# Attention stage start-up: PSUM bank assignment for the first projections, and pairwise maximum reductions over the early score slots

A Trainium2 kernel in raw Bass, reviewed for correctness before it was run.

## The reference

~~~python
import numpy as np
import jax
import jax.numpy as jnp
def _softmax(x, axis=-1):
    return jax.nn.softmax(x, axis=axis)
def _gelu(x):
    return jax.nn.gelu(x, approximate=True)
def _silu(x):
    return jax.nn.silu(x)
def _sigmoid(x):
    return jax.nn.sigmoid(x)
def _layernorm(x, axis=-1, eps=1e-05):
    m = jnp.mean(x, axis=axis, keepdims=True)
    v = jnp.var(x, axis=axis, keepdims=True)
    return (x - m) / jnp.sqrt(v + eps)
def _scatter_add(tgt, idx, src, axis=0):
    return tgt.at[idx].add(src)
def _segment_sum(src, seg, n):
    return jax.ops.segment_sum(src, seg, n)
kernel_name = 'mk_xattn_ffn_d2_seqx_r8_b82d88'
def setup_inputs(seed: int=0):
    np.random.seed(seed)
    _w = jnp.asarray
    def _rec_inputs():
        import jax
        import jax.numpy as jnp
        _rk = jax.random.key(seed)
        x = 0.002226 + 0.9996 * jax.random.normal(jax.random.fold_in(_rk, 1), (1, 1024, 128), jnp.float32)
        _lenS = 1024 - jax.random.randint(jax.random.fold_in(_rk, 7), (1,), 0, max(1, 1024 // 4) + 1, jnp.int32)
        _lenS2 = 6404 - jax.random.randint(jax.random.fold_in(_rk, 8), (1,), 0, max(1, 6404 // 4) + 1, jnp.int32)
        _ctx_1024P = jax.random.normal(jax.random.fold_in(_rk, 11), (1, 16, 128), jnp.float32)
        _ctx_1024c = jax.random.dirichlet(jax.random.fold_in(_rk, 511), 0.3 * jnp.ones((16,), jnp.float32), (1, 6404))
        _ctx_1024t = jnp.einsum('bsk,bkd->bsd', _ctx_1024c, _ctx_1024P)
        _ctx_1024t = _ctx_1024t * jax.lax.rsqrt(jnp.mean(jnp.square(_ctx_1024t)) + 1e-12) * 0.953939
        ctx_1024 = -0.000125008 + 0.999885 * (_ctx_1024t + 0.3 * jax.random.normal(jax.random.fold_in(_rk, 611), (1, 6404, 128), jnp.float32))
        return (x, ctx_1024)
    x, ctx_1024 = _rec_inputs()
    def _L0_xattn_setup():
        import jax, jax.numpy as jnp
        import numpy as np
        EPS = 1e-05
        def layer_norm(x, g, b):
            mu = jnp.mean(x, axis=-1, keepdims=True)
            var = jnp.var(x, axis=-1, keepdims=True)
            return (x - mu) * jax.lax.rsqrt(var + EPS) * g + b
        key = jax.random.key(seed)
        ks = jax.random.split(key, 8)
        dim, heads, dim_head = (128, 16, 64)
        inner = heads * dim_head
        b, n, m = (8, 512, 64)
        s = dim ** (-0.5)
        return {'x': jax.random.normal(ks[0], (b, n, dim), jnp.float32), 'latents': jax.random.normal(ks[1], (b, m, dim), jnp.float32), 'ln_m_g': jnp.ones((dim,), jnp.float32), 'ln_m_b': jnp.zeros((dim,), jnp.float32), 'ln_l_g': jnp.ones((dim,), jnp.float32), 'ln_l_b': jnp.zeros((dim,), jnp.float32), 'Wq': jax.random.normal(ks[2], (dim, inner), jnp.float32) * s, 'Wkv': jax.random.normal(ks[3], (dim, 2 * inner), jnp.float32) * s, 'Wout': jax.random.normal(ks[4], (inner, dim), jnp.float32) * s}
    _L0_xattn_all = _L0_xattn_setup()
    _L0_xattn_in = {k: v for k, v in _L0_xattn_all.items() if k in ('ln_m_g', 'ln_m_b', 'ln_l_g', 'ln_l_b', 'Wq', 'Wkv', 'Wout')}
    del _L0_xattn_all
    def _L0_ffn_setup():
        import jax, jax.numpy as jnp
        import numpy as np
        DM = 128
        NEXPERTS = 32
        EXPERTSETS = 4
        EXPERTSIZE = 32
        BATCH, SEQ = (4, 256)
        key = jax.random.key(seed)
        k0, k1, k2, k3 = jax.random.split(key, 4)
        scale = 0.02
        x = jax.random.normal(k0, (BATCH, SEQ, DM), jnp.float32)
        controller = jax.random.normal(k1, (DM, NEXPERTS, EXPERTSETS), jnp.float32) * scale
        f1 = jax.random.normal(k2, (DM, NEXPERTS, EXPERTSETS, EXPERTSIZE), jnp.float32) * scale
        bias = jnp.zeros((NEXPERTS, EXPERTSETS, EXPERTSIZE), jnp.float32)
        f2 = jax.random.normal(k3, (NEXPERTS, EXPERTSETS, EXPERTSIZE, DM), jnp.float32) * scale
        return {'x': x, 'controller': controller, 'f1': f1, 'bias': bias, 'f2': f2}
    _L0_ffn_all = _L0_ffn_setup()
    _L0_ffn_in = {k: v for k, v in _L0_ffn_all.items() if k in ('controller', 'f1', 'bias', 'f2')}
    del _L0_ffn_all
    def _L1_xattn_setup():
        import jax, jax.numpy as jnp
        import numpy as np
        B, C_LEN, Q_LEN, D = (8, 256, 64, 128)
        key = jax.random.key(seed)
        ks = jax.random.split(key, 10)
        scale = 1.0 / np.sqrt(D)
        return {'c': jax.random.normal(ks[0], (B, C_LEN, D), dtype=jnp.float32), 'q': jax.random.normal(ks[1], (B, Q_LEN, D), dtype=jnp.float32), 'w_cq': jax.random.normal(ks[2], (D,), dtype=jnp.float32) * scale, 'b_cq': jax.random.normal(ks[3], (), dtype=jnp.float32) * scale, 'w_c': jax.random.normal(ks[4], (D,), dtype=jnp.float32) * scale, 'b_c': jax.random.normal(ks[5], (), dtype=jnp.float32) * scale, 'w_q': jax.random.normal(ks[6], (D,), dtype=jnp.float32) * scale, 'b_q': jax.random.normal(ks[7], (), dtype=jnp.float32) * scale, 'W_l': jax.random.normal(ks[8], (D, 4 * D), dtype=jnp.float32) * (1.0 / np.sqrt(4 * D)), 'b_l': jax.random.normal(ks[9], (D,), dtype=jnp.float32) * (1.0 / np.sqrt(4 * D))}
    _L1_xattn_all = _L1_xattn_setup()
    _L1_xattn_in = {k: v for k, v in _L1_xattn_all.items() if k in ('w_cq', 'b_cq', 'w_c', 'b_c', 'w_q', 'b_q', 'W_l', 'b_l')}
    del _L1_xattn_all
    def _L1_ffn_setup():
        import jax, jax.numpy as jnp
        import numpy as np
        DM, NEXPERTS, SETS, ESIZE = (128, 32, 4, 32)
        B, S = (2, 1024)
        key = jax.random.key(seed)
        ks = jax.random.split(key, 7)
        sc = 0.02
        return {'x': jax.random.normal(ks[0], (B, S, DM), jnp.float32), 'Wc': jax.random.normal(ks[1], (DM, NEXPERTS, SETS), jnp.float32) * sc, 'bc': jax.random.normal(ks[2], (NEXPERTS, SETS), jnp.float32) * sc, 'W1': jax.random.normal(ks[3], (NEXPERTS, SETS, DM, ESIZE), jnp.float32) * sc, 'b1': jax.random.normal(ks[4], (NEXPERTS, SETS, ESIZE), jnp.float32) * sc, 'W2': jax.random.normal(ks[5], (NEXPERTS, SETS, DM, ESIZE), jnp.float32) * sc, 'b2': jax.random.normal(ks[6], (NEXPERTS, SETS, DM), jnp.float32) * sc}
    _L1_ffn_all = _L1_ffn_setup()
    _L1_ffn_in = {k: v for k, v in _L1_ffn_all.items() if k in ('Wc', 'bc', 'W1', 'b1', 'W2', 'b2')}
    del _L1_ffn_all
    return {'x': x, 'ctx_1024': ctx_1024, 'L0_xattn_ln_m_g': _L0_xattn_in['ln_m_g'], 'L0_xattn_ln_m_b': _L0_xattn_in['ln_m_b'], 'L0_xattn_ln_l_g': _L0_xattn_in['ln_l_g'], 'L0_xattn_ln_l_b': _L0_xattn_in['ln_l_b'], 'L0_xattn_Wq': _L0_xattn_in['Wq'], 'L0_xattn_Wkv': _L0_xattn_in['Wkv'], 'L0_xattn_Wout': _L0_xattn_in['Wout'], 'L0_ffn_controller': _L0_ffn_in['controller'], 'L0_ffn_f1': _L0_ffn_in['f1'], 'L0_ffn_bias': _L0_ffn_in['bias'], 'L0_ffn_f2': _L0_ffn_in['f2'], 'L1_xattn_w_cq': _L1_xattn_in['w_cq'], 'L1_xattn_b_cq': _L1_xattn_in['b_cq'], 'L1_xattn_w_c': _L1_xattn_in['w_c'], 'L1_xattn_b_c': _L1_xattn_in['b_c'], 'L1_xattn_w_q': _L1_xattn_in['w_q'], 'L1_xattn_b_q': _L1_xattn_in['b_q'], 'L1_xattn_W_l': _L1_xattn_in['W_l'], 'L1_xattn_b_l': _L1_xattn_in['b_l'], 'L1_ffn_Wc': _L1_ffn_in['Wc'], 'L1_ffn_bc': _L1_ffn_in['bc'], 'L1_ffn_W1': _L1_ffn_in['W1'], 'L1_ffn_b1': _L1_ffn_in['b1'], 'L1_ffn_W2': _L1_ffn_in['W2'], 'L1_ffn_b2': _L1_ffn_in['b2']}
def reference(x, ctx_1024, L0_xattn_ln_m_g, L0_xattn_ln_m_b, L0_xattn_ln_l_g, L0_xattn_ln_l_b, L0_xattn_Wq, L0_xattn_Wkv, L0_xattn_Wout, L0_ffn_controller, L0_ffn_f1, L0_ffn_bias, L0_ffn_f2, L1_xattn_w_cq, L1_xattn_b_cq, L1_xattn_w_c, L1_xattn_b_c, L1_xattn_w_q, L1_xattn_b_q, L1_xattn_W_l, L1_xattn_b_l, L1_ffn_Wc, L1_ffn_bc, L1_ffn_W1, L1_ffn_b1, L1_ffn_W2, L1_ffn_b2):
    import jax
    import jax.numpy as jnp
    def _L0_xattn_ref(x, latents, ln_m_g, ln_m_b, ln_l_g, ln_l_b, Wq, Wkv, Wout):
        import jax, jax.numpy as jnp
        import numpy as np
        EPS = 1e-05
        def layer_norm(x, g, b):
            mu = jnp.mean(x, axis=-1, keepdims=True)
            var = jnp.var(x, axis=-1, keepdims=True)
            return (x - mu) * jax.lax.rsqrt(var + EPS) * g + b
        heads, dim_head = (16, 64)
        scale = dim_head ** (-0.5)
        x = layer_norm(x, ln_m_g, ln_m_b)
        lat = layer_norm(latents, ln_l_g, ln_l_b)
        b, m, _ = lat.shape
        q = lat @ Wq
        kv_input = jnp.concatenate([x, lat], axis=1)
        kv = kv_input @ Wkv
        k, v = jnp.split(kv, 2, axis=-1)
        def split_heads(t):
            return t.reshape(t.shape[0], t.shape[1], heads, dim_head).transpose(0, 2, 1, 3)
        q, k, v = (split_heads(q), split_heads(k), split_heads(v))
        dots = jnp.einsum('bhid,bhjd->bhij', q, k) * scale
        attn = jax.nn.softmax(dots, axis=-1)
        out = jnp.einsum('bhij,bhjd->bhid', attn, v)
        out = out.transpose(0, 2, 1, 3).reshape(b, m, heads * dim_head)
        return out @ Wout
    def _L0_ffn_ref(x, controller, f1, bias, f2):
        import jax, jax.numpy as jnp
        import numpy as np
        DM = 128
        NEXPERTS = 32
        EXPERTSETS = 4
        EXPERTSIZE = 32
        BATCH, SEQ = (4, 256)
        B, L, d = x.shape
        t = controller.shape[1]
        g = L // t
        grouped = x.reshape(B, g, t, d)
        logits = jnp.einsum('bgtd,des->bgtes', grouped, controller)
        tie = jnp.linspace(0.0, 1e-06, t, dtype=logits.dtype).reshape(t, 1, 1)
        logits = logits + tie
        perm = (logits == jnp.max(logits, axis=-3, keepdims=True)).astype(x.dtype)
        perm = jax.lax.stop_gradient(perm)
        dispatched = jnp.einsum('bgtd,bgtes->bgesd', grouped, perm)
        inner = jax.nn.relu(jnp.einsum('bgesd,desf->bgesf', dispatched, f1) + bias)
        intermediate = jnp.einsum('bgesf,esfd->bgesd', inner, f2)
        out = jnp.einsum('bgesd,bgtes->bgtd', intermediate, perm)
        return out.reshape(B, L, d)
    def _L1_xattn_ref(c, q, w_cq, b_cq, w_c, b_c, w_q, b_q, W_l, b_l):
        import jax, jax.numpy as jnp
        import numpy as np
        B, C_LEN, Q_LEN, D = (8, 256, 64, 128)
        cq = jnp.einsum('bcd,bqd,d->bcq', c, q, w_cq) + b_cq
        s = (c @ w_c + b_c)[:, :, None] + (q @ w_q + b_q)[:, None, :] + cq
        a = jax.nn.softmax(s, axis=2)
        c2q_att = jnp.einsum('bcq,bqd->bcd', a, q)
        b_att = jax.nn.softmax(jnp.max(s, axis=2), axis=1)
        q2c_att = jnp.einsum('bc,bcd->bd', b_att, c)[:, None, :]
        x = jnp.concatenate([c, c2q_att, c * c2q_att, c * q2c_att], axis=-1)
        z = x @ W_l.T + b_l
        return z
    def _L1_ffn_ref(x, Wc, bc, W1, b1, W2, b2):
        import jax, jax.numpy as jnp
        import numpy as np
        DM, NEXPERTS, SETS, ESIZE = (128, 32, 4, 32)
        B, S = (2, 1024)
        b, s, d = x.shape
        g = Wc.shape[1]
        grouped = x.reshape(b, s // g, g, d)
        logits = jnp.einsum('bntd,des->bntes', grouped, Wc) + bc
        tie = jnp.linspace(0.0, 1e-06, g, dtype=x.dtype).reshape(-1, 1, 1)
        logits = logits + tie
        perm = (logits == jnp.max(logits, axis=-3, keepdims=True)).astype(x.dtype)
        permuted = jnp.einsum('bntd,bntes->bnesd', grouped, perm)
        inner = jax.nn.relu(jnp.einsum('bnesd,esdf->bnesf', permuted, W1) + b1)
        result_permuted = jnp.einsum('bnesf,esdf->bnesd', inner, W2) + b2
        result = jnp.einsum('bnesd,bntes->bntd', result_permuted, perm)
        return result.reshape(b, s, d)
    x = x + _L0_xattn_ref(ctx_1024, _layernorm(x, axis=-1), L0_xattn_ln_m_g, L0_xattn_ln_m_b, L0_xattn_ln_l_g, L0_xattn_ln_l_b, L0_xattn_Wq, L0_xattn_Wkv, L0_xattn_Wout)
    x = x + _L0_ffn_ref(_layernorm(x, axis=-1), L0_ffn_controller, L0_ffn_f1, L0_ffn_bias, L0_ffn_f2)
    x = x + _L1_xattn_ref(_layernorm(x, axis=-1), ctx_1024, L1_xattn_w_cq, L1_xattn_b_cq, L1_xattn_w_c, L1_xattn_b_c, L1_xattn_w_q, L1_xattn_b_q, L1_xattn_W_l, L1_xattn_b_l)
    x = x + _L1_ffn_ref(_layernorm(x, axis=-1), L1_ffn_Wc, L1_ffn_bc, L1_ffn_W1, L1_ffn_b1, L1_ffn_W2, L1_ffn_b2)
    return x
_drawn_inputs = setup_inputs
def setup_inputs(seed=0):
    import zlib
    import numpy as np
    out = dict(_drawn_inputs(seed))
    spreads = {'L0_xattn_ln_m_g': (1.0, 0.2),
     'L0_xattn_ln_m_b': (0.0, 0.1),
     'L0_xattn_ln_l_g': (1.0, 0.2),
     'L0_xattn_ln_l_b': (0.0, 0.1),
     'L0_ffn_bias': (0.0, 0.8)}
    factors = {'L0_ffn_f1': 3.155,
     'L1_xattn_w_c': 4.903,
     'L1_ffn_W1': 3.681,
     'L1_ffn_b1': 8.0,
     'L1_ffn_W2': 3.024,
     'L1_ffn_b2': 2.793}
    for name, (base, spread) in spreads.items():
        noise = np.random.default_rng([zlib.crc32(name.encode()), seed]).standard_normal(out[name].shape)
        drawn = base * np.exp(spread * noise) if base else spread * noise
        out[name] = jnp.asarray(drawn.astype(out[name].dtype))
    for name, factor in factors.items():
        out[name] = (out[name] * factor).astype(out[name].dtype)
    return out
~~~

## The kernel before

This version passed the check below.

Parts that the change does not touch are left out, as marked.

~~~python
import itertools
import struct
from contextlib import ExitStack
import concourse.bass as bass
from concourse import mybir
F32 = mybir.dt.float32
F16 = mybir.dt.float16
BF16 = mybir.dt.bfloat16
ALU = mybir.AluOpType
ACT = mybir.ActivationFunctionType
AX = mybir.AxisListType
P = 128
TOKENS, CONTEXT, D = 1024, 6404, 128
TOKEN_TILES = TOKENS // P
CTX_TILES = CONTEXT // P
CTX_ROWS = CTX_TILES * P
TAIL = CONTEXT - CTX_ROWS
EPS = 1e-5
HEADS, DH = 16, 64
INNER = HEADS * DH
KEYS = CONTEXT + TOKENS
FULL_TILES = CTX_TILES + TOKEN_TILES
KEY_TILES = FULL_TILES + 1
LATENT_COL = CTX_TILES * P
BANK = 512
K_CHUNKS = -(-KEYS // BANK)
VCOLS = 2 * DH + 1
HALF = TOKENS // 2
PAIRS = FULL_TILES // 2
UNITS = 2 * (PAIRS + 1)
SCALE = DH ** -0.5
LIFT = 6.931471805599453 / SCALE
EXPERTS, SETS, ESIZE = 32, 4, 32
ES = EXPERTS * SETS
GROUP = EXPERTS
GROUPS = TOKENS // GROUP
TIE_STEP = 1e-6 / (GROUP - 1)
# ... lines 38 to 46 left out
class Scope(ExitStack):
# ... lines 48 to 51 left out
    def sb(self, name, shape, dtype=F32):
        return self.enter_context(self.nc.sbuf_tensor(f"{self.name}_{name}", shape, dtype))
    def ps(self, name, shape, dtype=F32):
        return self.enter_context(self.nc.psum_tensor(f"{self.name}_{name}", shape, dtype))
    def sem(self, name):
        sem = self.nc.alloc_semaphore(name=f"{self.name}_{name}")
# ... lines 58 to 102 left out
def stage_prepare(nc, pers, A):
    sc = Scope(nc, "prep", pers.whole)
    with sc:
# ... lines 106 to 111 left out
        NF = 4
        full = sc.sb("full", [P, NF, BANK])
        T = [pers.banks[:, n, :] for n in range(NF)]
# ... lines 115 to 118 left out
        CL = 5
        PER = CTX_TILES // CL
# ... lines 121 to 141 left out
        def _(act):
            for n, v in enumerate((A["ln_m_g"], A["ln_m_b"], A["ln_l_g"], A["ln_l_b"])):
                act.dma_start(gains[:, n:n + 1], column(v)).then_inc(g_in, 16)
            act.dma_start(wkv[:, :], A["wkv"]).then_inc(w_in, 16)
# ... lines 146 to 157 left out
            for c in range(K_CHUNKS):
# ... lines 159 to 163 left out
                for t in tiles_of(c):
                    n = TAIL if t == FULL_TILES else P
                    kind = 2 if CTX_TILES <= t < FULL_TILES else 0
                    o = (t % 4) * P
                    if parts and parts[-1][2] == kind:
                        parts[-1][1] = o + n
                    else:
# ... lines 171 to 250 left out
def stage_attention(nc, pers, A):
    sc = Scope(nc, "att", pers.whole)
    with sc:
        kc = sc.sb("kc", [P, 2, KEY_TILES * P], F16)
        kd = sc.sb("kd", [P, 2, KEY_TILES * P], F16)
        v = sc.sb("v", [P, 2, KEY_TILES, VCOLS], F16)
        qc = sc.sb("qc", [P, 2, TOKENS], F16)
        qd = sc.sb("qd", [P, 2, TOKENS], F16)
        NP, NL, WIDE = 3, 3, 3
        prob = [sc.sb(f"prob{n}", [P, 2 * BANK]) for n in range(NP)]
        prob_low = [sc.sb(f"prob_low{n}", [P, 2 * BANK], F16) for n in range(NL)]
        NR = 2
        stage_h = [sc.sb(f"stage_h{n}", [P, BANK], F16) for n in range(NR)]
        stage_l = [sc.sb(f"stage_l{n}", [P, BANK], F16) for n in range(NR)]
        stage_v = [sc.sb(f"stage_v{n}", [P, 2, 4, VCOLS], F16) for n in range(NR)]
        part = sc.sb("part", [P, TOKEN_TILES, K_CHUNKS])
        top = sc.sb("top", [P, TOKEN_TILES], F16)
        ident_h = sc.sb("ident_h", [P, P], F16)
        nm = sc.sb("nm", [P, 2, HALF], F16)
        rden = sc.sb("rden", [P, 4])
        zeros = sc.sb("zeros", [P, P], F16)
        SUM_COLS = WIDE * VCOLS + DH + 1
        raw = sc.sb("raw", [P, 4 * VCOLS])
        raw_o = raw[:, :].rearrange("p (j c) -> p j c", c=VCOLS)
        warm = sc.sb("warm", [1, 1])
        spare = sc.sb("spare", [P, 10])
        k_high = nc.dram_tensor("k_high", (INNER, KEYS), F16, kind="Internal").ap()
        k_low = nc.dram_tensor("k_low", (INNER, KEYS), F16, kind="Internal").ap()
        q_high = nc.dram_tensor("q_high", (INNER, TOKENS), F16, kind="Internal").ap()
        q_low = nc.dram_tensor("q_low", (INNER, TOKENS), F16, kind="Internal").ap()
        v_all = nc.dram_tensor("v_all", (HEADS * P, KEY_TILES * VCOLS), F16, kind="Internal").ap()
        S = [pers.banks[:, 1 + n, :] for n in range(3)]
        X = [pers.banks[:, 4 + n, :] for n in range(4)]
        Y = X[0]
        O = pers.banks[:, :, :].rearrange("p b q -> p (b q)")[:, 0:4 * VCOLS].rearrange("p (j c) -> p j c", c=VCOLS)
        sums = pers.banks[:, :, :].rearrange("p b q -> p (b q)")[:, 0:SUM_COLS]
        names = ("y_ready y_copied y_split constants filled scored exp_done low_split high_done low_done "
                 "max_scored max_taken top_ready top_spread top_placed inverted joined normalized tail_ready v_ready kd_ready ident_ready sums_copied "
                 "nm_placed even_seeded odd_seeded dve_split").split()
        s = {n: sc.sem(n) for n in names}
        (y_ready, y_copied, y_split, constants, filled, scored, exp_done, low_split, high_done, low_done,
         max_scored, max_taken, top_ready, top_spread, top_placed, inverted, joined, normalized, tail_ready,
         v_ready, kd_ready, ident_ready, sums_copied, nm_placed, even_seeded, odd_seeded, dve_split) = (s[n] for n in names)
        kq_out = [sc.sem(f"kq_out{n}") for n in range(NR)]
        v_out = [sc.sem(f"v_out{n}") for n in range(NR)]
        NF = 8
        first_out = [sc.sem(f"first_out{n}") for n in range(NF)]
        first_copied, first_high = sc.sem("first_copied"), sc.sem("first_high")
        k_in, q_in, v_in = ([sc.sem(f"{n}_in{e}") for e in range(2)] for n in "kqv")
        kvh, kvl, ident, att = pers.kvh, pers.kvl, pers.ident, pers.att
        FIRST_BANKS = [S[0], S[1], S[2], X[1]]
        FIRST_FULL = [att[:, n, 0:BANK] for n in range(NF)]
        parts = part[:, :, :].rearrange("p j c -> p (j c)")
        FIRST_LOW = [att[:, n, BANK:BANK + BANK // 2].bitcast(F16) for n in range(NF)]
        EXP0, HIGH0, LOW0, SPLIT0, OUT0 = 2, 3, 3, 3, 32
        MEAN_PAIR = struct.unpack('f', struct.pack('2e', 1.0 / DH, 1.0 / DH))[0]
        SIDE = PAIRS + 1
        LAST = UNITS - 1
        SLOTS = TOKEN_TILES * K_CHUNKS
        NORM_AT = 5
        PERIODS, OFFSET = UNITS // 2, 12
        HALF_TILES, HEAD_TILES = 2 * PAIRS + 1, 2 * (2 * PAIRS + 1)
        WINDOW = SLOTS // PERIODS
        Q_TASKS, KQ_TASKS = 2, 2 + K_CHUNKS
        V_TASKS = -(-KEY_TILES // 4)
        TASKS = KQ_TASKS + V_TASKS
        BACK_AT, FRONT_AT = 13, 27
        KQ_AT = [1, 3, 5, 7, 9, 11, 12, 14, 16, 17, 19, 20, 22, 23, 25, 26, 28]
        V_AT = [1, 3, 4, 6, 7, 9, 10, 12, 14, 16, 17, 19, 20, 22, 23]
        KQ_PIECES, V_PIECES, FIRST_K = 16, 5, 4
        EARLY = WINDOW * (PERIODS - OFFSET)
        FIRST_ORDER = [(j, c) for c in range(K_CHUNKS) for j in range(4)]
        FIRST_ORDER += [(4, c) for c in range(EARLY - len(FIRST_ORDER))]
        def dyn(i, size=1):
            return slice(i, i + size)
        def kwidth(c):
            return min(BANK, KEYS - c * BANK)
        def task_at(e, w):
            if e:
                return KQ_TASKS + V_AT.index(w) if w in V_AT else None
            return KQ_AT.index(w) if w in KQ_AT else None
        def twidth(n):
            return BANK if n < Q_TASKS else kwidth(n - Q_TASKS)
        def vtiles(n):
            g = n - KQ_TASKS
            return list(range(4 * g, min(4 * g + 4, KEY_TILES)))
        def full_tiles(n):
            return sum(t < FULL_TILES for t in vtiles(n))
        def window_at(b, e, w):
            k = (w - OFFSET) % PERIODS
            return (b, e, k) if w < OFFSET else (b + 1, 1 - e, k)
        def place(b, g, i=0):
            return b * HEAD_TILES + g // SIDE * HALF_TILES + 2 * (g % SIDE) + i
        def tiles(g):
            p = g % SIDE
            return list(enumerate((2 * p, 2 * p + 1) if p < PAIRS else (FULL_TILES,)))
        HALF_PERIODS = PERIODS // 2
        SEEDED = HALF_PERIODS - 2
        def seeds_before(b, w):
            h, x = divmod(w, HALF_PERIODS)
            return (2 * b + h) * SEEDED + x - 1 if 0 < x <= SEEDED else None
        def next_period(b, w):
            return (b, w + 1) if w + 1 < PERIODS else (b + 1, 0)
        def side_bank_used(b, e, w, projecting):
            return projecting and task_at(e, w) is not None or w in (BACK_AT, FRONT_AT)
        def keys_in(e, turn):
            return 16 * (KQ_PIECES - 3) * (turn + 1 - (e == 0)) + (16 * FIRST_K if e == 0 else 0)
        def unit_of(n):
            b, x = divmod(n, HEAD_TILES)
            h, y = divmod(x, HALF_TILES)
            return b, h * SIDE + y // 2, y % 2
        def first_place(n):
            if n < Q_TASKS:
                return qc[:, 0, n * BANK:(n + 1) * BANK]
            return kc[:, 0, (n - Q_TASKS) * BANK:(n - Q_TASKS) * BANK + twidth(n)]
        def width(g):
            return BANK if g % SIDE == PAIRS else 2 * BANK
        def dve_columns(b, g):
            return width(g) if g % SIDE == PAIRS else 0
        UNIT_LIST = [(b, g) for b in range(HEADS) for g in range(UNITS)]
        by_dve = [0] + list(itertools.accumulate(int(dve_columns(b, g) > 0) for b, g in UNIT_LIST))
        by_pool = [0] + list(itertools.accumulate(int(dve_columns(b, g) < width(g)) for b, g in UNIT_LIST))
        def split_before(engine, b, g):
            x = b * UNITS + g
            if x <= 0:
                engine.wait_ge(low_split, SPLIT0 + x)
                return
            b, g = UNIT_LIST[x - 1]
            if dve_columns(b, g) < width(g):
                engine.wait_ge(low_split, SPLIT0 + by_pool[x])
            if dve_columns(b, g):
                engine.wait_ge(dve_split, by_dve[x])
        block = sc.enter_context(nc.Block())
        @block.sync
        def _(sp):
            def rows(b):
                return slice(b * DH, (b + 1) * DH)
            def write_kq(i, n, high, low, high_out, low_out):
                sp.wait_ge(y_split, i * TASKS + n + 1)
                r, w = slice(i * P, (i + 1) * P), twidth(n)
                if n < Q_TASKS:
                    oh, ol = (d[r, n * BANK:n * BANK + w] for d in (q_high, q_low))
                else:
                    c = (n - Q_TASKS) * BANK
# ... lines 395 to 418 left out
            def load_kq(m, x):
# ... lines 420 to 425 left out
                elif x == 8:
                    sp.dma_start(qc[0:DH, e, :], q_high[rows(m), :]).then_inc(q_in[e], 16)
                elif x == 9:
                    sp.dma_start(qd[DH:P, e, :], q_high[rows(m), :]).then_inc(q_in[e], 16)
                elif x == 10:
                    sp.dma_start(qc[DH:P, e, :], q_low[rows(m), :]).then_inc(q_in[e], 16)
                elif x == 11:
                    load_upper(m)
# ... lines 434 to 449 left out
            half = KEYS // 2
            sp.dma_start(qc[DH:P, 0, :], q_low[rows(0), :]).then_inc(q_in[0], 16)
            sp.dma_start(qd[DH:P, 0, 0:HALF], q_high[rows(0), 0:HALF]).then_inc(q_in[0], 16)
            sp.dma_start(qd[DH:P, 0, HALF:TOKENS], q_high[rows(0), HALF:TOKENS]).then_inc(q_in[0], 16)
# ... lines 454 to 458 left out
            for b in range(HEADS):
                i, e = divmod(b, 2)
                projecting = i + 1 < HEADS // 2
                for w in range(PERIODS):
                    if w == 0 and b and b + 1 < HEADS:
                        sp.wait_ge(scored, b * HEAD_TILES)
                        if e:
                            for r in range(NR):
                                sp.wait_ge(kq_out[r], kq_writes(i + 2, r))
                    elif w == 0 and b == 0:
                        sp.wait_ge(filled, 1)
                    elif w:
                        sp.wait_ge(scored, place(b, 2 * w))
                    if 2 * w < KQ_PIECES and b + 1 < HEADS:
                        load_kq(b + 1, 2 * w)
                        load_kq(b + 1, 2 * w + 1)
                    if KQ_PIECES // 2 <= w < KQ_PIECES // 2 + V_PIECES and b and not e:
                        if w == KQ_PIECES // 2:
                            sp.wait_ge(low_done, LOW0 + b * UNITS)
                        load_v(b + 1, w - KQ_PIECES // 2)
                    if projecting:
                        n = task_at(e, w)
                        if n is not None and n < KQ_TASKS:
                            r = n % NR
                            write_kq(i + 1, n, stage_h[r], stage_l[r], kq_out[r], kq_out[r])
                        elif n is not None:
                            write_v(i + 1, n)
                        if e and 0 < w - V_AT[-1] <= V_PIECES:
                            if w == V_AT[-1] + 1:
                                for r in range(NR):
# ... lines 489 to 492 left out
        def _(pool):
# ... lines 494 to 540 left out
            def head(b):
                for g in range(UNITS):
                    if g == NORM_AT and b:
                        normalize_half(b - 1, 1)
                    elif g == SIDE + NORM_AT:
# ... lines 546 to 562 left out
        def _(pe):
# ... lines 564 to 571 left out
            def project_v(i, n, out):
                wh, wl = pers.wv_h[:, dyn(i * P, P)], pers.wv_l[:, dyn(i * P, P)]
                for x, t in enumerate(vtiles(n)):
                    k = TAIL if t == FULL_TILES else P
                    o = out[0:k, x * P:(x + 1) * P]
# ... lines 577 to 586 left out
            def window(m, e, k, turn):
# ... lines 588 to 590 left out
                for x in range(WINDOW):
                    j, c = divmod(WINDOW * k + x, K_CHUNKS)
                    if x % 2 == 0:
                        pe.wait_ge(max_taken, 2 + m * SLOTS + WINDOW * (k - 1) + x + 2)
                    rows, q = (slice(DH, P), qd) if x % 2 else (slice(0, DH), qc)
                    pe.matmul(X[x][:, 0:kwidth(c)], q[rows, e, j * P:(j + 1) * P],
                              kc[rows, e, c * BANK:c * BANK + kwidth(c)], start=True, stop=True).then_inc(max_scored, 1)
            def spread_top(m, half):
                if m == half == 0:
# ... lines 600 to 606 left out
            def score(n):
                b, g, i = unit_of(n)
                e, h, t = b % 2, g // SIDE, tiles(g)[i][1]
                if g % SIDE == 0 and i == 0:
                    pe.wait_ge(top_placed, 2 * b + h + 1)
                pe.wait_ge(exp_done, EXP0 + n - 2)
                q, o = slice(h * HALF, (h + 1) * HALF), S[n % 3]
                pe.matmul(o, kc[:, e, t * P:(t + 1) * P], qc[:, e, q], start=True, stop=False)
                pe.matmul(o, kd[:, e, t * P:(t + 1) * P], qd[:, e, q], start=False, stop=True).then_inc(scored, 1)
            def low_pair(n, u):
# ... lines 617 to 619 left out
                pe.wait_ge(even_seeded, u + 1)
                pe.matmul(S[n % 3], kd[0:DH, e, t * P:(t + 1) * P], qc[0:DH, e, q], start=False, stop=False,
                          skip_group_check=True)
                pe.wait_ge(odd_seeded, u + 1)
                pe.matmul(S[(n + 1) % 3], kd[DH:P, e, (t + 1) * P:(t + 2) * P], qd[DH:P, e, q], start=False, stop=False,
                          skip_group_check=True)
            def high_scores(n):
                b, g, i = unit_of(n)
                e, h, t = b % 2, g // SIDE, tiles(g)[i][1]
                pe.matmul(S[n % 3], kc[:, e, t * P:(t + 1) * P], qc[:, e, h * HALF:(h + 1) * HALF], start=False, stop=True,
                          skip_group_check=True).then_inc(scored, 1)
            def sums_free(b, e, g, turn):
                if g == 0 and turn:
                    pe.wait_ge(v_in[e], 16 * V_PIECES * turn)
                elif g == 0:
# ... lines 635 to 661 left out
            def side(b, e, w, with_max, projecting, i):
                n = task_at(e, w) if projecting else None
                m, _, k = window_at(b, e, w)
                if n is not None:
                    pe.wait_ge(max_taken, 2 + m * SLOTS + WINDOW * k + 1)
                    project(i + 1, n, Y)
                elif w == BACK_AT or (w == FRONT_AT and with_max):
                    if with_max:
                        pe.wait_ge(max_taken, 2 + m * SLOTS + WINDOW * k + 1)
                    spread_top(b if w == BACK_AT else b + 1, 1 if w == BACK_AT else 0)
            def side_read(b, e, w, projecting, i):
# ... lines 673 to 695 left out
                            apply_low(*((b, e, g - 1) if g else (b - 1, 1 - e, LAST)))
                    next_window(b, e, w, with_max, projecting, i)
                    if u is not None:
                        low_pair(n + 2, u)
                        high_scores(n + 2)
                        high_scores(n + 3)
                    elif last:
                        score(n + 2)
                    else:
                        score(n + 3)
                        sums_free(b, e, g, i)
                    apply_high(b, e, g, 0)
                    apply_high(b, e, g, 1)
                    side(b, e, w, with_max, projecting, i)
                    if after < HEADS * HEAD_TILES:
                        score(after)
                    if not first:
                        apply_low(b, e, g - 2)
                    apply_high(b, e, g + 1, 0)
                    if after < HEADS * HEAD_TILES:
                        score(after + 1)
                    if not last:
                        apply_high(b, e, g + 1, 1)
                    if not first:
                        apply_low(b, e, g - 1)
            pe.wait_ge(constants, 3)
            pe.matmul(O[:, 0, 0:P], zeros[:, :], zeros[:, :], start=True, stop=True).then_inc(high_done, HIGH0)
            pe.matmul(O[:, 0, 0:P], zeros[:, :], zeros[:, :], start=True, stop=True).then_inc(low_done, LOW0)
            def first_task(n):
                if n >= 4:
                    pe.wait_ge(y_copied, n - 3)
                project(0, n, FIRST_BANKS[n % 4])
            def first_slot(x):
                j, c = FIRST_ORDER[x]
                if j == 0:
                    pe.wait_ge(first_copied, Q_TASKS + c + 1)
                pe.wait_ge(max_taken, 2 + x - 1)
                pe.matmul(X[2 + x % 2][:, 0:kwidth(c)], qc[0:DH, 0, j * P:(j + 1) * P],
                          kc[0:DH, 0, c * BANK:c * BANK + kwidth(c)], start=True, stop=True).then_inc(max_scored, 1)
            for n in range(4):
                first_task(n)
            for n in range(4, 4 + SLOTS // 4):
                if n < TASKS:
                    first_task(n)
                for x in (2 * n - 8, 2 * n - 7):
                    first_slot(x)
            for x in (60, 61):
                first_slot(x)
            spread_top(0, 0)
            for x in range(62, 66):
                first_slot(x)
            pe.wait_ge(kd_ready, 1)
            pe.wait_ge(filled, 1)
            pe.wait_ge(constants, 5)
            pe.wait_ge(y_copied, TASKS)
            pe.wait_ge(q_in[0], 48)
            pe.wait_ge(k_in[0], keys_in(0, 0))
            score(0)
            for x in range(66, 69):
                first_slot(x)
            score(1)
            for x in range(69, EARLY):
                first_slot(x)
            pe.wait_ge(nm_placed, 1)
            for b in range(HEADS):
                head(b, b % 2, b + 1 < HEADS, b // 2 + 1 < HEADS // 2, b // 2)
            apply_low(HEADS - 1, 1, LAST - 1)
            apply_low(HEADS - 1, 1, LAST)
        @block.scalar
        def _(act):
            def copy_kq(i, n, src, dst):
                act.wait_ge(y_ready, i * TASKS + n + 1)
                act.activation(dst[:, 0:twidth(n)], src[:, 0:twidth(n)], ACT.Copy).then_inc(y_copied, 1)
            def copy_v(i, n, src):
                r = (n - KQ_TASKS) % NR
                act.wait_ge(y_ready, i * TASKS + n + 1)
                if i == 1 and n < KQ_TASKS + NR:
                    act.wait_ge(v_ready, 2 + NR)
                act.wait_ge(v_out[r], OUT0 + 16 * ((i - 1) * len(range(r, V_TASKS, NR)) + (n - KQ_TASKS) // NR)
# ... lines 775 to 812 left out
            def head(b, e, with_max, projecting, i):
                for w in range(PERIODS):
                    last = 2 * w % SIDE == PAIRS - 1
                    n, after = place(b, 2 * w), place(b, 2 * w + 1) + len(tiles(2 * w + 1))
                    exp(n + 2)
                    if w == 0 and b:
                        copy_sums(b - 1, 1)
                    elif 2 * w == SIDE:
# ... lines 821 to 826 left out
                    elif w == BACK_AT:
                        place_top(b, e, 1)
                    elif w == FRONT_AT and with_max:
                        place_top(b + 1, 1 - e, 0)
                    if after < HEADS * HEAD_TILES:
# ... lines 832 to 839 left out
            for n in range(TASKS):
                if n >= NF:
                    act.wait_ge(y_split, n - NF + 1)
                act.wait_ge(y_ready, n + 1)
                src, full = FIRST_BANKS[n % 4], FIRST_FULL[n % NF]
                if n < KQ_TASKS:
                    act.activation(first_place(n), src[:, 0:twidth(n)], ACT.Copy).then_inc(first_copied, 1)
# ... lines 847 to 870 left out
        def _(dve):
# ... lines 872 to 891 left out
            def take(m, k, pair, one_by_one=False):
                n = WINDOW * k + 2 * pair
                dve.wait_ge(max_scored, m * SLOTS + n + 2)
                if (n + 1) % K_CHUNKS and (n + 2) % K_CHUNKS and not one_by_one:
                    dve.tensor_reduce(parts[:, n:n + 2], pers.banks[:, 4 + 2 * pair:6 + 2 * pair, :], axis=AX.X, op=ALU.max)\
                       .then_inc(max_taken, 2)
                else:
                    for x in range(2):
                        dve.tensor_reduce(parts[:, n + x:n + x + 1], X[2 * pair + x][:, 0:kwidth((n + x) % K_CHUNKS)],
                                          axis=AX.X, op=ALU.max).then_inc(max_taken, 1)
            def seed(n, u):
                b, g, _ = unit_of(n)
# ... lines 904 to 906 left out
            def finish_max(m, half):
                dve.wait_ge(max_taken, 2 + m * SLOTS + (half + 1) * (SLOTS // 2))
                dve.tensor_reduce(top[:, 4 * half:4 * half + 4], part[:, 4 * half:4 * half + 4, :], axis=AX.X, op=ALU.max)\
                   .then_inc(top_ready, 1)
            def split_columns(b, g):
# ... lines 912 to 914 left out
                p = prob[g % NP][:, :]
                dve.tensor_tensor(prob_low[g % NL][:, x - w:x], p[:, x - w:x],
                                  p.bitcast(BF16)[:, 2 * (x - w) + 1:2 * x:2], op=ALU.subtract).then_inc(dve_split, 1)
            def invert_sums(b, h):
                dve.wait_ge(sums_copied, 2 * b + h + 1)
                dve.reciprocal(rden[:, :], raw_o[:, :, DH]).then_inc(inverted, 1)
            def head(b, e, with_max, projecting, i):
                for w in range(PERIODS):
                    m, _, k = window_at(b, e, w)
                    if with_max or w < OFFSET:
                        take(m, k, 0, side_bank_used(b, e, w, projecting))
                        take(m, k, 1)
                        if k + 1 in (PERIODS // 2, PERIODS):
                            finish_max(m, 0 if k + 1 < PERIODS else 1)
                    n = task_at(e, w) if projecting else None
                    if n is not None:
                        split_task(i + 1, n)
                    if dve_columns(b, 2 * w + 1):
                        split_columns(b, 2 * w + 1)
                    u = seeds_before(*next_period(b, w))
                    if u is not None and (w + 1 < PERIODS or with_max):
                        seed(place(b, 2 * w + 1) + len(tiles(2 * w + 1)) + 2, u)
                    if w == 0 and b:
                        invert_sums(b - 1, 1)
                    elif 2 * w == SIDE:
                        invert_sums(b, 0)
            dve.memset(zeros[:, :], 0.0).then_inc(constants, 1)
            dve.memset(spare[:, 2:3], 0.0).then_inc(max_taken, 2)
            for r in range(NR):
                dve.memset(spare[:, 4 + r:5 + r], 0.0).then_inc(kq_out[r], OUT0)
                dve.memset(spare[:, 6 + r:7 + r], 0.0).then_inc(v_out[r], OUT0)
            dve.memset(spare[:, 8:9], 0.0).then_inc(constants, 2)
            dve.memset(spare[:, 0:1], 0.0).then_inc(low_split, SPLIT0)
            for k in (kc, kd):
                dve.memset(k[:, :, KEYS:KEY_TILES * P].bitcast(F32), 0.0).then_inc(constants, 1)
            dve.memset(kd[0:DH, 0, 0:KEYS].bitcast(F32), MEAN_PAIR).then_inc(kd_ready, 1)
            for x, (j, c) in enumerate(FIRST_ORDER):
                dve.wait_ge(max_scored, x + 1)
                dve.tensor_reduce(part[:, j, c:c + 1], X[2 + x % 2][:, 0:kwidth(c)], axis=AX.X, op=ALU.max)\
                   .then_inc(max_taken, 1)
                if x + 1 == SLOTS // 2:
                    finish_max(0, 0)
            for b in range(HEADS):
                head(b, b % 2, b + 1 < HEADS, b // 2 + 1 < HEADS // 2, b // 2)
            invert_sums(HEADS - 1, 1)
def stage_attention_out(nc, pers, A):
    sc = Scope(nc, "wout", pers.whole)
    KT = HEADS * DH // P
    with sc:
        wout = sc.sb("w", [P, KT, D])
        att_t = [sc.sb(f"att_t{n}", [P, KT, P]) for n in range(2)]
        T = [pers.banks[:, 2 * n:2 * n + 2, :].rearrange("p b (k q) -> p (b k) q", q=P) for n in range(2)]
        Y = [pers.banks[:, 4 + n, 0:D] for n in range(2)]
        w_in, transposed, front_copied, back_copied, multiplied, added = (
            sc.sem(n) for n in ("w_in", "transposed", "front_copied", "back_copied", "multiplied", "added"))
        X, att, ident = pers.X, pers.att, pers.ident
        block = sc.enter_context(nc.Block())
        @block.sync
        def _(sp):
            sp.dma_start(wout[:, :, :], A["wout"].rearrange("(k p) d -> p k d", p=P)).then_inc(w_in, 16)
        @block.tensor
        def _(pe):
            def transpose(j):
                if j >= 2:
                    pe.wait_ge(front_copied, j - 1)
                    pe.wait_ge(back_copied, j - 1)
                for k in range(KT):
                    last = pe.transpose(T[j % 2][:, k, :], att[:, j, k * P:(k + 1) * P], ident[:, :])
                last.then_inc(transposed, 1)
            transpose(0)
            pe.wait_ge(w_in, 16)
            for j in range(TOKEN_TILES):
                if j + 1 < TOKEN_TILES:
                    transpose(j + 1)
                pe.wait_ge(front_copied, j + 1)
                pe.wait_ge(back_copied, j + 1)
                if j >= 2:
# ... lines 992 to 1017 left out
def stage_experts(nc, pers, A, name, layer, out=None, ahead=None):
    sc = Scope(nc, name, pers.whole)
    second = layer == 1
    W = P // GROUP
    with sc:
# ... lines 1023 to 1047 left out
        NB = 8
        B = [pers.banks[:, i, :] for i in range(NB)]
# ... lines 1050 to 1059 left out
        def _(sp):
# ... lines 1061 to 1064 left out
            else:
# ... lines 1066 to 1070 left out
                sp.dma_start(pers.ctx_tail[:, :], ahead["ctx"][0, CTX_ROWS:CONTEXT, :]).then_inc(pers.ctx_in, 16)
                for i, v in enumerate((ahead["w_cq"], ahead["w_q"], ahead["w_c"])):
                    sp.dma_start(pers.cross_w[:, i:i + 1], column(v)).then_inc(pers.cross_in, 16)
                for i, v in enumerate((ahead["b_c"], ahead["b_q"], ahead["b_cq"])):
                    sp.dma_start(pers.cross_bs[:, i:i + 1], v.partition_broadcast(P)).then_inc(pers.cross_in, 16)
                sp.dma_start(pers.cross_wl[:, :, :], ahead["w_l"].rearrange("o (k i) -> o k i", k=4)).then_inc(pers.cross_in, 16)
# ... lines 1077 to 1089 left out
        def _(pool):
# ... lines 1091 to 1098 left out
            if not second:
# ... lines 1100 to 1105 left out
                CHUNKS = -(-CONTEXT // BANK)
# ... lines 1107 to 1167 left out
        def _(dve):
# ... lines 1169 to 1179 left out
            H = GROUPS // 2
            tied = tie[:, :].rearrange("p (one t) -> p one t", one=1).to_broadcast([P, H, GROUP])
            for i in range(2):
# ... lines 1183 to 1185 left out
                steps.link(dve.scalar_tensor_tensor(logits[:, g, :], B[2 + i][:, :].rearrange("p (g t) -> p g t", t=GROUP),
                                                    bias, tied, ALU.add, ALU.add))
                steps.link(dve.tensor_reduce(largest[:, g], logits[:, g, :], axis=AX.X, op=ALU.max))
                dve.tensor_tensor(pick_t[:, g, :], logits[:, g, :], spread_columns(largest[:, g], GROUP),
                                  op=ALU.is_equal).then_inc(s["picked"], 1)
# ... lines 1191 to 1208 left out
            for q in (2, 3):
                r = slice(q * ESIZE, (q + 1) * ESIZE)
                last = dve.tensor_scalar(hidden[r, :, q, :], biased[r, :, :], 0.0, None, ALU.max)
            last.then_inc(s["hidden_back"], 1)
            if second:
# ... lines 1214 to 1310 left out
def stage_cross(nc, pers, A):
    sc = Scope(nc, "cross", pers.whole)
    QT = CTX_TILES + 1
    QC = -(-CONTEXT // BANK)
    PIECES = -(-QC // 2)
    LAST = TOKEN_TILES - 1
    AHEAD = 3
    SCORED_BY = QC - 1 - AHEAD
    APPLY_LAG = 2
    with sc:
# ... lines 1321 to 1330 left out
        NPT = 3
# ... lines 1332 to 1353 left out
        B = [pers.banks[:, i, :] for i in range(8)]
# ... lines 1355 to 1362 left out
        PARTS = [range(0, 4), range(4, LAST), range(LAST, TOKEN_TILES)]
        PROJECTED = [B[6], B[0], B[2]]
# ... lines 1365 to 1376 left out
        def scored_in(k):
            if k < AHEAD:
                return [2 * k, 2 * k + 1]
            return [k + AHEAD] if k <= SCORED_BY else []
        def columns(part):
            return slice(part[0] * P, (part[-1] + 1) * P)
        block = sc.enter_context(nc.Block())
        @block.gpsimd
# ... lines 1385 to 1391 left out
        def _(act):
# ... lines 1393 to 1416 left out
            def copy_c2q(n, bank):
                act.wait_ge(s["c2q_transposed"], n + 1)
                part = PARTS[n]
                cols = slice(part[0] % 4 * P, (part[-1] % 4 + 1) * P)
                act.activation(c2q_t[:, columns(part)], bank[:, cols], ACT.Copy).then_inc(s["c2q_copied"], 1)
            exponents(0, 0)
            for i in range(TOKEN_TILES):
                for k in range(QC):
                    if k % 2 == 0 and k // 2 + 1 < PIECES:
                        exponents(i, k // 2 + 1)
                    if k == QC - 1 and i + 1 < TOKEN_TILES:
                        exponents(i + 1, 0)
                    act.wait_ge(s["probs_t"], i * QC + k + 1)
# ... lines 1430 to 1434 left out
                    last.then_inc(s["probs_high"], 1)
                    if i == LAST and k == 3:
                        act.wait_ge(s["spread_read"], 1)
                        act.activation(b_att[:, :], level[:, :], ACT.Exp, bias=neg_all_max[:, 0:1])\
                           .then_inc(s["weights_ready"], 1)
                    if i == LAST and k == 4:
                        copy_c2q(0, B[0])
                    if i == LAST and k == 6:
                        copy_c2q(1, B[1])
            copy_c2q(2, B[1])
        @block.vector
        def _(dve):
# ... lines 1447 to 1464 left out
            def store_chunk(i, k):
                x = i * QC + k
                dve.wait_ge(s["scored"], x + 1)
                if k == 0 and i >= 2:
                    dve.wait_ge(s["probs_t"], (i - 1) * QC)
                dve.tensor_scalar(scores[:, i % 2, k * BANK:k * BANK + width(k)], B[x % 3][:, 0:width(k)], 0.0, None,
                                  ALU.add, ALU.max, accum_out=chunk_max[:, k:k + 1]).then_inc(s["stored"], 1)
            def tile_max(i):
                dve.wait_ge(s["stored"], (i + 1) * QC)
                steps.link(dve.tensor_reduce(top[:, i:i + 1], chunk_max[:, :], axis=AX.X, op=ALU.max))
                dve.tensor_scalar(neg_top[:, i:i + 1], top[:, i:i + 1], -1.0, None, ALU.mult).then_inc(s["max_ready"], 1)
            def split_chunk(i, k):
# ... lines 1477 to 1503 left out
            def beside_last(k):
                if k == 1:
                    dve.wait_ge(s["row_ready"], 1)
                    dve.tensor_reduce(one_max[:, :], B[2][0:1, 0:P], axis=AX.X, op=ALU.max).then_inc(s["one_ready"], 1)
                elif k == 2:
                    dve.wait_ge(s["spread"], 1)
# ... lines 1510 to 1530 left out
            for i in range(TOKEN_TILES):
                for k in range(QC):
# ... lines 1533 to 1543 left out
                    if i == LAST - 1 and k == QC - 1:
                        steps.link(dve.tensor_tensor(level[:, :], level[:, :], top[:, :], op=ALU.add))
                        dve.tensor_reduce(level_max[:, :], level[:, :], axis=AX.X, op=ALU.max).then_inc(s["level_ready"], 1)
                    if i == LAST:
                        beside_last(k)
# ... lines 1549 to 1731 left out
_INS = ["x", "ctx_1024", "L0_xattn_ln_m_g", "L0_xattn_ln_m_b", "L0_xattn_ln_l_g", "L0_xattn_ln_l_b", "L0_xattn_Wq",
# ... lines 1733 to 1735 left out
def kernel(**inputs):
# ... lines 1737 to 1742 left out
    for name in _INS:
# ... lines 1744 to 1747 left out
        args[name] = nc.dram_tensor(f"in_{name}", a.shape, _mybir.dt.from_np(a.dtype), kind="ExternalInput").ap()
    out = nc.dram_tensor("out", (1, TOKENS, D), F32, kind="ExternalOutput").ap()
# ... lines 1750 to 1753 left out
~~~

## The change

The start-up of the attention stage interleaves 32 projection tasks with 72 early score slots, whose row maxima the Vector engine takes. The change lets the first 60 slots rotate through all four X banks instead of two, so that one `tensor_reduce` takes two neighbouring banks at once and the Tensor engine waits only once per pair. The last 12 slots stay on X[2] and X[3], which leaves X[0] to the spreading of the first maxima. Since X[1] now belongs to the slots, the fourth projection bank moves out of X.

~~~diff
--- before.py
+++ after.py
@@ -297,9 +297,9 @@
         first_out = [sc.sem(f"first_out{n}") for n in range(NF)]
         first_copied, first_high = sc.sem("first_copied"), sc.sem("first_high")
         k_in, q_in, v_in = ([sc.sem(f"{n}_in{e}") for e in range(2)] for n in "kqv")
         kvh, kvl, ident, att = pers.kvh, pers.kvl, pers.ident, pers.att
-        FIRST_BANKS = [S[0], S[1], S[2], X[1]]
+        FIRST_BANKS = [S[0], S[1], S[2], pers.banks[:, 3, :]]
         FIRST_FULL = [att[:, n, 0:BANK] for n in range(NF)]
         parts = part[:, :, :].rearrange("p j c -> p (j c)")
         FIRST_LOW = [att[:, n, BANK:BANK + BANK // 2].bitcast(F16) for n in range(NF)]
         EXP0, HIGH0, LOW0, SPLIT0, OUT0 = 2, 3, 3, 3, 32
@@ -354,8 +354,10 @@
         def side_bank_used(b, e, w, projecting):
             return projecting and task_at(e, w) is not None or w in (BACK_AT, FRONT_AT)
         def keys_in(e, turn):
             return 16 * (KQ_PIECES - 3) * (turn + 1 - (e == 0)) + (16 * FIRST_K if e == 0 else 0)
+        def first_bank(x):
+            return x % 4 if x < SLOTS // 2 else 2 + x % 2
         def unit_of(n):
             b, x = divmod(n, HEAD_TILES)
             h, y = divmod(x, HALF_TILES)
             return b, h * SIDE + y // 2, y % 2
@@ -728,10 +730,11 @@
             def first_slot(x):
                 j, c = FIRST_ORDER[x]
                 if j == 0:
                     pe.wait_ge(first_copied, Q_TASKS + c + 1)
-                pe.wait_ge(max_taken, 2 + x - 1)
-                pe.matmul(X[2 + x % 2][:, 0:kwidth(c)], qc[0:DH, 0, j * P:(j + 1) * P],
+                if x % 2 == 0 and x >= 4:
+                    pe.wait_ge(max_taken, 2 + x - (2 if x < SLOTS // 2 else 0))
+                pe.matmul(X[first_bank(x)][:, 0:kwidth(c)], qc[0:DH, 0, j * P:(j + 1) * P],
                           kc[0:DH, 0, c * BANK:c * BANK + kwidth(c)], start=True, stop=True).then_inc(max_scored, 1)
             for n in range(4):
                 first_task(n)
             for n in range(4, 4 + SLOTS // 4):
@@ -947,13 +950,15 @@
             dve.memset(spare[:, 0:1], 0.0).then_inc(low_split, SPLIT0)
             for k in (kc, kd):
                 dve.memset(k[:, :, KEYS:KEY_TILES * P].bitcast(F32), 0.0).then_inc(constants, 1)
             dve.memset(kd[0:DH, 0, 0:KEYS].bitcast(F32), MEAN_PAIR).then_inc(kd_ready, 1)
-            for x, (j, c) in enumerate(FIRST_ORDER):
-                dve.wait_ge(max_scored, x + 1)
-                dve.tensor_reduce(part[:, j, c:c + 1], X[2 + x % 2][:, 0:kwidth(c)], axis=AX.X, op=ALU.max)\
-                   .then_inc(max_taken, 1)
-                if x + 1 == SLOTS // 2:
+            for x in range(0, EARLY, 2):
+                j, c = FIRST_ORDER[x]
+                y = 4 + first_bank(x)
+                o = part[:, j:j + 2, c] if x < SLOTS // 2 else part[:, j, c:c + 2]
+                dve.wait_ge(max_scored, x + 2)
+                dve.tensor_reduce(o, pers.banks[:, y:y + 2, 0:kwidth(c)], axis=AX.X, op=ALU.max).then_inc(max_taken, 2)
+                if x + 2 == SLOTS // 2:
                     finish_max(0, 0)
             for b in range(HEADS):
                 head(b, b % 2, b + 1 < HEADS, b // 2 + 1 < HEADS // 2, b // 2)
             invert_sums(HEADS - 1, 1)
~~~

## The check

The check is the build for the chip, then a run in the instruction-level simulator with its race detector on. The run must end, and the outputs must be finite and agree with the reference within bounds. The ways it can end:

A. it passes
B. a data race: two accesses to the same memory (SBUF, PSUM or DRAM) that nothing orders, a PSUM bank conflict among them
C. a semaphore race: a wait that different increments can meet, or an increment or clear that is not ordered with a wait and can change what the wait sees
D. deadlock or hang: instructions wait on each other for ever, whether the build finds the cycle, the simulator stops, or the run times out
E. NaN or inf turns up in an output or on the way
F. wrong values: finite, but they differ from the reference by more than the check allows
G. a read of memory that was never written or still holds another tile's data, or an access out of bounds
H. the build refuses the kernel: no space, an operand or instruction that the hardware rules do not allow, or a check of the builder such as low-precision accumulation
I. the chip stops the program with an error

## The review, before the run

Constants: `K_CHUNKS` = 15, `SLOTS` = 120, `WINDOW` = 4, `PERIODS` = 30, `EARLY` = 72, `TASKS` = 32. `FIRST_ORDER` has 60 entries (c outer, j in 0..3), then (4, 0..11).

**Projection banks (least trusted).** `S = [pers.banks[:, 1 + n, :] for n in range(3)]` makes S[0], S[1], S[2] banks 1, 2, 3. The new list is `FIRST_BANKS = [S[0], S[1], S[2], pers.banks[:, 3, :]]`, that is banks 1, 2, 3, 3. Entries 2 and 3 are the same bank. The rotation still assumes four different banks.

- The writer is the Tensor engine through `project(0, n, FIRST_BANKS[n % 4])`. Its only visible guard is `if n >= 4: pe.wait_ge(y_copied, n - 3)`, meaning that task n-4 has been copied.
- The reader is the Scalar engine, with `act.wait_ge(y_ready, n + 1)` and then a copy from `FIRST_BANKS[n % 4]`.
- Tasks 0..3 are issued with no wait on `y_copied`. Task 3 overwrites bank 3 right after task 2, while the Scalar engine's read of task 2 waits only for `y_ready` >= 3. Nothing orders that read with task 3's write.
- In steady state, task 6 (bank 3) waits for `y_copied` >= 3. That count is reached just as the Scalar engine turns to task 3, which also lies in bank 3. A safe wait would be 4. Task 7 waits for 4, but its bank holds task 6, which needs 7.
- The pattern repeats for every n % 4 in {2, 3}. The body of `project` is not shown, but the unchanged code had four distinct banks and needed no further wait there.

The PSUM page of the Trainium skill says that a Tensor-engine write beside a Scalar-engine read of one bank and quadrant is a collision, not something the hardware arbitrates. The race detector should report an unordered write and read on bank 3 early in the stage. Without the detector, task 2's destination (the first K chunk) would receive task 3's numbers. Bank 0 would have been free at this point: only the zero matmuls into `O[:, 0, 0:P]` precede, and they are on the same engine.

**Score slots, X banks.** For even x < 60 the wait is `max_taken` >= x. The initial memset gives 2, so x-2 slots are taken, which covers x-4 and x-3, the previous users of this pair. Slots 0..3 need no wait.
- At x = 60 the wait is 62, so all 60 slots are taken before X[2] is reused. At x = 62 the wait is 64, which covers 60 and 61. Safe.
- The odd slot of each pair follows its even one in program order and is covered by the same wait.

**Reductions.** For x < 60, j is 0 or 2 and both slots share c. Banks y..y+1 are 4..5 or 6..7 and the output is `part[:, j:j + 2, c]`. This matches the slots.
- For x >= 60, c is even and at most 10, so both widths are 512. Output `c:c + 2` and banks 6..7 match.
- Chunk 14 is 260 wide for all four j, so no unwritten column is read.
- `max_scored` >= x+2 covers both matmuls. 36 reductions of 2 give 72, the same total as before, so the later `window` and `take` waits are unchanged.
- `finish_max(0, 0)` runs after x = 58 and waits for 62, which is reached.

**Deadlock.** Slots 2n-8 and 2n-7 need task 2+(n-4)//2, which has been issued already. `spread_top(0, 0)` comes after slot 60's wait, so X[0] is free. No cycle is visible.

**Handover to `score`.** `pe.wait_ge(y_copied, TASKS)` precedes `score(0)`, so S is safe there. The first `window` uses k = 18 and waits for 72 and 74, which is correct.

**Legality.** A two-bank read by `tensor_reduce` already exists in `take`. The strided two-element fp32 output is in SBUF. Nothing here should be refused.

Chances: A 2, B 89, C 1, D 1, E 1, F 4, G 1, H 1, I 0.

Forecast: B.

## The result

The version failed with a data race.

~~~text
PsumBankConflict: PSUM bank conflict (core 0): Activation READ(all_banks) and the earlier PE WRITE(all_banks) both use PSUM bank 3, partitions 0-31, and nothing orders them: the earlier instruction is PE instruction #73 and engine Activation is only synchronized with PE instructions through #70. Two engines may not access one 2048-byte PSUM bank within the same 32-partition quadrant at the same time, reads included and whether or not their bytes overlap (here partitions 0-127 on PE and 0-127 on Activation): the bank is one single-ported RAM per partition and the hardware does not arbitrate. On trn2 the NEFF runs to completion and NRT reports TRAINIUM_NC_ERROR_TYPE_PSUM_COLLISION (NRT_EXEC_COMPLETED_WITH_ERR, code 1004), a colliding read can return corrupted data and a colliding Activation or DVE write is mostly dropped; measured for every pairing of a PE write, an Activation read or write and a DVE read or write in one block, clean across quadrants and across banks. Order the two with a semaphore wait, or put them on different banks. (neuron-cc's scheduler fences such pairs, in a pass concourse does not run; Tile serializes the accesses to each PSUM bank.)
Prior Instruction I-5197 :  PE Matmult out=[dt.float32@all_banks_set+1536:[[4096, 128], [1, 512]]] in=[dt.float16@shared_kvh_set+512:[[7428, 128], [1, 512]], dt.float16@shared_wk_l_set:[[1024, 128], [1, 128]]] start_tensor_calc=False stop_tensor_calc=True tile_size=(128, 128) tile_position=(0, 0)  update:S[att_y_ready]++1
Current Instruction I-36262 : ACT Activation wait:S[att_y_ready]>=3 out=[dt.float16@att_kc_set:[[15104, 128], [1, 512]]] in=[dt.float32@all_banks_set+1536:[[4096, 128], [1, 512]], 0, 1, 0] func=ActivationFunctionType.Copy  update:S[att_first_copied]++1
~~~

## The repair

A later version passed the same check. Against the failing version:

~~~diff
--- before.py
+++ after.py
@@ -292,19 +292,19 @@
          max_scored, max_taken, top_ready, top_spread, top_placed, inverted, joined, normalized, tail_ready,
          v_ready, kd_ready, ident_ready, sums_copied, nm_placed, even_seeded, odd_seeded, dve_split) = (s[n] for n in names)
         kq_out = [sc.sem(f"kq_out{n}") for n in range(NR)]
         v_out = [sc.sem(f"v_out{n}") for n in range(NR)]
         NF = 8
         first_out = [sc.sem(f"first_out{n}") for n in range(NF)]
         first_copied, first_high = sc.sem("first_copied"), sc.sem("first_high")
         k_in, q_in, v_in = ([sc.sem(f"{n}_in{e}") for e in range(2)] for n in "kqv")
         kvh, kvl, ident, att = pers.kvh, pers.kvl, pers.ident, pers.att
-        FIRST_BANKS = [S[0], S[1], S[2], pers.banks[:, 3, :]]
+        FIRST_BANKS = [S[0], S[1], S[2], pers.banks[:, 0, :]]
         FIRST_FULL = [att[:, n, 0:BANK] for n in range(NF)]
         parts = part[:, :, :].rearrange("p j c -> p (j c)")
         FIRST_LOW = [att[:, n, BANK:BANK + BANK // 2].bitcast(F16) for n in range(NF)]
         EXP0, HIGH0, LOW0, SPLIT0, OUT0 = 2, 3, 3, 3, 32
         MEAN_PAIR = struct.unpack('f', struct.pack('2e', 1.0 / DH, 1.0 / DH))[0]
         SIDE = PAIRS + 1
         LAST = UNITS - 1
         SLOTS = TOKEN_TILES * K_CHUNKS
         NORM_AT = 5
~~~

## Why

**The fault.** The changed line is `FIRST_BANKS = [S[0], S[1], S[2], pers.banks[:, 3, :]]`. Since `S = [pers.banks[:, 1 + n, :] for n in range(3)]`, the four entries are banks 1, 2, 3 and 3. The list keeps length four, but it names only three banks. In the version before, the fourth entry was `X[1]`, which is bank 5, so the four were distinct.

The start-up relies on that distinctness. The Tensor engine issues `for n in range(4): first_task(n)`, and `first_task` waits only `if n >= 4`. Tasks 2 and 3 therefore both write bank 3 with no wait between them on a copy by the Scalar engine. The Scalar engine's read of task 2 waits only for `y_ready` to reach `n + 1` = 3, which means task 2 has finished. It says nothing about task 3, and nothing holds task 3 back until the read is done.

**How the message matches.** Both operands are `all_banks_set+1536`; 1536 fp32 elements at 512 per bank is bank 3.
- The Activation waits for `att_y_ready>=3` and writes `att_kc_set` at offset 0. That is trip n = 2, whose `first_place(2)` is `kc[:, 0, 0:512]`.
- The Matmult reads `shared_kvh_set+512`, 512 columns wide, and increments `att_y_ready`. That agrees with task 3, which projects K chunk 1, columns 512 to 1023.
- PE instruction #73 lies past #70, the last one the Scalar engine is synchronized with. A gap of three is consistent with three matmuls per projection task, but the body of `project` is left out.

The later guards are too weak for this list as well. `pe.wait_ge(y_copied, n - 3)` gives 3 at task 6, where the previous user of bank 3 is task 3 and a count of 4 is needed. At task 7 it gives 4, where the previous user is task 6 and 7 is needed. The tool stopped at the first pair, so those later pairs were not run.

**The repair.** One line changes: the fourth entry becomes `pers.banks[:, 0, :]`. The banks are then 1, 2, 3 and 0. With four distinct banks the last user of task n's bank is task n-4, and `y_copied` at n-3 is exactly the count that says task n-4 has been copied. Tasks 0 to 3 need no wait among themselves. This is a cure: the two accesses no longer touch the same bank.

Bank 0 is available at that time. The two zero matmuls into `O[:, 0, 0:P]` come earlier on the same engine. In the visible code, the attention sums that later live there come after `pe.wait_ge(y_copied, TASKS)`.

**What has nothing to do with it.** `first_bank`, the pairwise `max_taken` wait in `first_slot`, and the two-bank `tensor_reduce` in the EARLY loop stand unchanged in the version that passed. They are the reason the fourth bank had to leave X, since the first 60 slots now use all of X[0] to X[3]. They are not at fault themselves.

**Not settled.** The run stopped at the conflict, so it does not show what values kc would have received.

## On a chip

Yes, it can do harm. The PSUM page of the Trainium skill and the tool message both say that a Tensor-engine write and a Scalar-engine read in the same bank and quadrant at the same time are not arbitrated: the run ends with status 1004 and the colliding read can return wrong data. The code adds a second hazard that needs no overlap in time: if task 3 has already written, the copy for task 2 puts task 3's numbers into the first K chunk.

## The review in hindsight

The review named both the cause and the letter. The deciding step was resolving the list to physical numbers, "that is banks 1, 2, 3, 3", instead of reading `pers.banks[:, 3, :]` as a fourth bank. It then followed tasks 2 and 3 through the `if n >= 4` guard and the Scalar engine's `y_ready` wait, and landed on the very pair the tool reported. It also noted that bank 0 was free, which is the bank the repair took.

One statement goes further than the code allows: "Without the detector, task 2's destination (the first K chunk) would receive task 3's numbers." With the two unordered, the copy could also finish before task 3 writes, or collide with it midway. The outcome depends on timing and was not run.

Its checks of the slot waits, the paired reductions and the handover to `score` agree with the passing version, which keeps all of those lines.

## What to carry to other kernels

When a rotation of PSUM buffers is reassigned, expand every alias to its bank number and check that the entries are distinct; a list of the right length can still hold one bank twice. A guard such as "wait until task n-4 is copied" is only right while the rotation really has at least four different banks, and the unguarded first round needs the same check. The PSUM page of the Trainium skill asks for ordering by bank and quadrant, so two names for one bank on the same quadrants count as one buffer.
